# A change to a kernel

A Trainium2 kernel in raw Bass. Each change is traced through the code before it is run; then its result is given, and at the end why.

## The inputs

From the reference program:

~~~python
kernel_name = 'mk_gnn_preln_d4_gnn_r8_3b8757'
~~~

The reference program's inputs, by name, type and shape:

~~~text
x: float32 [12500, 32]
src: int32 [400000]
dst: int32 [400000]
edge_attr_3: float32 [400000, 3]
edge_attr_32: float32 [400000, 32]
edge_attr_5: float32 [400000, 5]
edge_weight1: float32 [400000, 1]
L1_gnn_Wq: float32 [32, 32]
L1_gnn_Wk: float32 [32, 32]
L1_gnn_Wv: float32 [32, 32]
L1_gnn_Wo: float32 [32, 32]
L2_gnn_W: float32 [32, 32]
L3_gnn_W: float32 [6, 8, 8]
~~~

## The kernel

This version passes the check below. Parts that the changes do not touch are left out, as marked.

~~~python
from contextlib import ExitStack
import math
import numpy as np
import concourse.bass as bass
from concourse import mybir
F32 = mybir.dt.float32
I32 = mybir.dt.int32
I16 = mybir.dt.int16
BF16 = mybir.dt.bfloat16
F32R = mybir.dt.float32r
ALU = mybir.AluOpType
ACT = mybir.ActivationFunctionType
AX_X = mybir.AxisListType.X
P = 128
D = 32
G = 4
J = 25
CH = D * J
RING = 5
LAYERS = 4
PT = 14
SH = 9
SINGLE, DIAG = 7, 3
COEFS = SINGLE + DIAG
PRODUCTS = 7
BIG = 1.0e30
FAR = -(2.0 ** 100)
H0 = 14
PE_COLS = ((7, 7, 6, 6, 6), (5, 5, 5, 5, 4), (7, 7, 6, 6, 6), (4, 4, 4, 4, 4))
PE_MAX = max(max(c) for c in PE_COLS)
BIT_BUFS = (4, 4, 4, 4)
LOOK = (4, 4, 4, 4)
TILE_BUFS = (4, 2, 4, 2)
TILE_BANKS = ((4, 5, 7, 6), (4, 5), (2, 3, 4, 5), (4, 5))
LN_EPS = 1.0e-5
Z_EPS = 1.0e-6
START = 1
H0_BUF = (0, 1, 0, 1, 2)
SPANS = (slice(0, 512), slice(512, CH))
SINGLE_ROWS, SH_ROWS = 3 * G * SINGLE, 3 * G * COEFS
SPREAD_START = PRODUCTS * (RING - 1) + START
TILE_AFTER = (0, 2, 3, 4, 5)
M_COL, Z_COL = D, D + D // 2
LAYER3_TERMS = [(0, 0), (0, 1), (1, 2), (1, 3), (2, 2), (2, 5), (3, 2), (3, 5), (4, 5), (5, 4), (6, 4)]
def gnn_kernel(nc, x_in, src_c, src_pe, dst_c, dst_p, dst_blocks, pattern_c, sh_c, wq, wk, wv, wo, w2, w3,
               c_ones, c_tri, c_group, c_iota, c_half, c_diag, c_sel, c_expand, c_mz, c_coupling, c_target, c_shift, out):
    KT = x_in.shape[1]
    NCH = src_c.shape[0]
    TURNS = NCH // RING
    PIECES = KT // PT
    N_PAD = KT * P
    GE = NCH * CH
    E = G * GE
    PC = PT * D
    H1 = KT // H0
    KEYS = PE_MAX * (NCH + 2)
    assert NCH % RING == 0 and KT % PT == 0 and all(sum(PE_COLS[l]) % b[l] == 0 for l in range(LAYERS) for b in (TILE_BUFS, BIT_BUFS))
    assert all(sum(PE_COLS[l]) % LOOK[l] == 0 and all(n <= m for n, m in zip(PE_COLS[l], PE_COLS[0])) for l in range(LAYERS))
    assert LOOK[0] == TILE_BUFS[0] and all(LOOK[l] == BIT_BUFS[l] for l in range(1, LAYERS))
    h_table = nc.dram_tensor("h_table", [N_PAD, D], F32, kind="Internal").ap()
    q_table = nc.dram_tensor("q_table", [N_PAD, D], F32, kind="Internal").ap()
    q_edges = nc.dram_tensor("q_edges", [E + N_PAD, D], F32, kind="Internal").ap()
    key_rows = nc.dram_tensor("key_rows", [NCH + 2, PE_MAX * P], I16, kind="Internal").ap()
    h0_rows = nc.dram_tensor("h0_rows", [NCH + 2, PE_MAX * P], I16, kind="Internal").ap()
    hots = nc.dram_tensor("hots", [NCH + 3, PE_MAX, P, H1 * P], BF16, kind="Internal").ap()
    keep_flat = nc.dram_tensor("keep_flat", [E], F32, kind="Internal").ap()
    keep_rows = keep_flat.rearrange("(g c k) -> c g k", g=G, c=NCH)
    sh_split = nc.dram_tensor("sh_split", [NCH, 3, G * SINGLE * CH], BF16, kind="Internal").ap()
    diag_split = nc.dram_tensor("diag_split", [NCH, 3, G * DIAG * CH], BF16, kind="Internal").ap()
    sums = nc.dram_tensor("sums", [E, D], F32, kind="Internal").ap()
    attn = nc.dram_tensor("attn", [E, 2 * D], F32, kind="Internal").ap()
# ... lines 72 to 74 left out
    with ExitStack() as ctx:
        def sb(name, shape, dt=F32):
            return ctx.enter_context(nc.sbuf_tensor(name, shape, dt))
        def sem(name):
            return ctx.enter_context(nc.semaphore(name))
        def sems(name, n=RING):
            return [sem(f"{name}{r}") for r in range(n)]
# ... lines 82 to 88 left out
        aw = sb("aw", [P, 6, PT])
        idx = sb("idx", [P, RING, J], I32)
        first_idx = sb("first_idx", [G, 1], I32)
        first_q = sb("first_q", [G, D])
# ... lines 93 to 110 left out
        one_hot_hi = work[:, 7:9, :].rearrange("p a c -> p (a c)").bitcast(BF16)[:, 0:J * KT]\
            .rearrange("p (j n) -> p j n", n=KT)
        node_work = work[:, 10:14, :].rearrange("p a c -> p (a c)")[:, 0:6 * PC].rearrange("p (a c) -> p a c", c=PC)
        h_new, nT, nt = node_work[:, 0:2, :], node_work[:, 2:4, :], node_work[:, 4:6, :]
        mx = sb("mx", [P, CH + 1])
        sh_parts = u[:, :].bitcast(BF16)[:, 0:3 * J * COEFS].rearrange("p (k e) -> p k e", k=3)
        sh_rest = d[:, 0:J * COEFS]
        shT = [row[0:SH_ROWS, h * (CH // 2):(h + 1) * (CH // 2)].bitcast(BF16) for row in (u, d, Z) for h in range(2)][0:RING]
        weighted = [qT, qh, prod, ph]
        nb_wide = work[:, 12:14, :].rearrange("p a c -> p (a c)")[:, 0:CH + 1]
        mz_parts = qh[:, 0:3 * P].rearrange("p (a m) -> p a m", m=P)
        h0_width = max(PE_COLS[1]) * P // 2
        h0_keys = [work[0:H0, k, at:at + h0_width].bitcast(I16) for k, at in ((1, 0), (2, 0), (13, CH - h0_width))]
        h0_hots = [work[:, k, at:at + h0_width].bitcast(BF16) for k, at in ((8, 0), (9, 0), (11, CH - h0_width))]
        far = work[:, 9, h0_width:h0_width + H0 * D // 2].bitcast(BF16)
        bit_hots.append(mz[:, CH - H1 * P // 2:CH].bitcast(BF16).rearrange("p (h n) -> p h n", n=P))
        bit_hots.append(nb[:, 0:H1 * P // 2].bitcast(BF16).rearrange("p (h n) -> p h n", n=P))
        spare = work[:, 13, 6 * PC - 3 * CH:CH]
        samples = spare[:, 0:RING * J].bitcast(I32)
        dst_parts = spare[:, RING * J:RING * J + 2 * J].bitcast(I32).rearrange("p (a j) -> p a j", j=J)
        dst_pairs = spare[:, RING * J + 2 * J:RING * J + 4 * J].bitcast(I16).rearrange("p (a j b) -> p a j b", j=J, b=2)
        part_mean = prod[:, KT:5 * KT].rearrange("p (a k) -> p a k", k=KT)
        part_bias = hT[:, 0:4 * KT].rearrange("p (a k) -> p a k", k=KT)
        ones, tri, shift, corner = (mx[:, k * P:(k + 1) * P] for k in range(4))
        in_block = work[:, 5:9, :].rearrange("p a c -> p (a c)")[:, 0:KT * J].rearrange("p (k j) -> p k j", j=J)
        blocks = in_block.bitcast(I32)
        node_id, end = work[:, 9, 0:KT], work[:, 2, 0:KT]
        node_id_int = work[:, 9, KT:2 * KT].bitcast(I32)
        group_ones = sb("group_ones", [P, P])
        iota = sb("iota", [P, P], I16)
        half = sb("half", [P, 3])
# ... lines 142 to 144 left out
        def stage(parts, *shape):
            n = int(np.prod(shape))
            at, staged[0] = staged[0], staged[0] + n
            flat = node_rows[0:parts, at:at + n]
            return flat if len(shape) == 1 else flat.rearrange("p (a b) -> p a b", b=shape[1])
# ... lines 150 to 171 left out
        psum = ctx.enter_context(nc.psum_tensor("psum", [P, 8 * 512], F32))
# ... lines 173 to 183 left out
        block_ready, block_gathered, end_made = sem("block_ready"), sem("block_gathered"), sem("end_made")
        rows_gathered = [sems(f"rows_gathered{a}_") for a in range(2)]
        chunk_begun = sem("chunk_begun")
        parts_ready, keys_ready, keys_stored, keys_loaded = sem("parts_ready"), sem("keys_ready"), sem("keys_stored"), sems("keys_loaded")
        h0_stored, h0_loaded, h0_hot_made = sem("h0_stored"), sems("h0_loaded", 3), sem("h0_hot_made")
        hots_zeroed, hot_stored, hot_loaded = sem("hots_zeroed"), sems("hot_stored", BIT_BUFS[0]), sems("hot_loaded", 4)
        one_hot_made, one_hot_cast, tile_ready, tile_used, picked = sem("one_hot_made"), sem("one_hot_cast"), sem("tile_ready"), sem("tile_used"), sem("picked")
        rows_used, edge_used, keep_used = sems("rows_used"), sems("edge_used"), sems("keep_used")
        outs_ready, outs_stored = sems("outs_ready"), sems("outs_stored")
# ... lines 193 to 197 left out
        sh_made, sh_stored, shT_loaded = sem("sh_made"), sem("sh_stored"), sems("shT_loaded")
        bcast_ready, weighted_ready, weighted_used = sem("bcast_ready"), sem("weighted_ready"), sem("weighted_used")
        msg_scanned = sem("msg_scanned")
        mask_made = sem("mask_made")
        step = sem("step")
        h_ready, h_stored = sem("h_ready"), sems("h_stored", 2)
        q_ready, q_stored, q_scattered = sem("q_ready"), sem("q_stored"), sem("q_scattered")
        first_loaded, first_gathered, first_stored = sem("first_loaded"), sem("first_gathered"), sem("first_stored")
        node_index_ready, node_gathered = sem("node_index_ready"), sems("node_gathered", PIECES)
        border_loaded = sem("border_loaded")
        prep_lhs, prep_ps = sem("prep_lhs"), sem("prep_ps")
        var_ready, std_ready = sem("var_ready"), sem("std_ready")
        part_in, part_exp = sem("part_in"), sem("part_exp")
        mix_in, mix_ps, mix_out = sem("mix_in"), sem("mix_ps"), sem("mix_out")
        x_ready, x_stored = sem("x_ready"), sem("x_stored")
        gather_begun, gather_written = sem("gather_begun"), sem("gather_written")
        block = ctx.enter_context(nc.Block())
        def use(l, t, more=0):
            return t + (l * TURNS + 1 + more)
        def gathers(l, t, r, more=0):
            each = 16 * (J - PE_COLS[l][r])
            return t * each + (each * (1 + more) + (16 * TURNS * (J - PE_COLS[l - 2][r]) if l >= 2 else 0))
        per_turn = [sum(c) for c in PE_COLS]
        def written(l, t, r, j):
            before = sum(TURNS * (RING * J - per_turn[k]) for k in range(l))
            return t * (RING * J - per_turn[l]) + (before + sum(J - PE_COLS[l][k] for k in range(r)) + j + START)
        tile_base = [sum(TURNS * per_turn[k] + PE_COLS[k][0] for k in range(l)) for l in range(LAYERS + 1)]
        def first_tile(l, chunk):
            return chunk // RING * per_turn[l] + sum(PE_COLS[l][0:chunk % RING])
        def tiles(l, chunk, which):
            return [first_tile(l, chunk) + q for q in which if q < PE_COLS[l][chunk % RING]]
        def place(l, i):
            chunk = max(c for c in range(3 * RING) if first_tile(l, c) <= i)
            return chunk, i - first_tile(l, chunk)
        one_hot_base = [tile_base[l] + sum(LOOK[0:l]) for l in range(LAYERS + 1)]
        def hots_of(l, t, i):
            chunk, q = place(l, i)
            c = bass.ds(chunk if t is None else t * RING + chunk, 1)
            return hots[c, PE_MAX - PE_COLS[l][chunk % RING] + q, :, :].rearrange("o p n -> (o p) n")
        def stores_of(t, i):
            n = i // BIT_BUFS[0] + 1
            return (n if t is None else t * (per_turn[0] // BIT_BUFS[0]) + n) * 16
        def loads_before(l, b):
            return sum(TURNS * per_turn[k] // BIT_BUFS[k] + (PE_COLS[k][0] + 3 * BIT_BUFS[k] - 2 - b) // BIT_BUFS[k]
                       for k in range(1, l) if b < BIT_BUFS[k])
        def loads_of(l, t, i):
            n = loads_before(l, i % BIT_BUFS[l]) + i // BIT_BUFS[l] + 1
            return (n if t is None else t * (per_turn[l] // BIT_BUFS[l]) + n) * 16
        def tile_no(base, l, t, i):
            return base[l] + i if t is None else t * per_turn[l] + (base[l] + i)
        def keys_use(l, t, chunk):
            n = l * (TURNS + (1 if chunk % RING < 2 else 0)) + chunk // RING + 1
            return n if t is None else t + n
        def h0_use(t, chunk):
            r = chunk % RING
            b = H0_BUF[r]
            n = chunk // RING * H0_BUF.count(b) + H0_BUF[0:r + 1].count(b)
            return b, n if t is None else t * H0_BUF.count(b) + n
        def h0_made(t, chunk):
            return chunk + 1 + START if t is None else t * RING + (chunk + 1 + START)
        def h0_before(t, chunk):
            r = chunk % RING
            back = min(k for k in range(1, RING + 1) if H0_BUF[r - k] == H0_BUF[r])
            return chunk - back + 1 + START if t is None else t * RING + (chunk - back + 1 + START)
        def chunk_no(l, t, r, more=0):
            return t * RING + (l * NCH + r + 1 + more)
        @block.sync
        def _(sp):
# ... lines 266 to 283 left out
            def store_h(n):
                q = n % PIECES
                sp.wait_ge(h_ready, n + 1)
                sp.dma_start(h_table[q * PT * P:(q + 1) * PT * P, :].rearrange("(k p) f -> p k f", p=P),
                             h_new[:, n % 2, :].rearrange("p (k f) -> p k f", f=D)).then_inc(h_stored[n % 2], 16)
# ... lines 289 to 293 left out
            def load_keys(l, t, chunk):
                n = PE_COLS[l][chunk % RING] * P
                c = bass.ds(chunk if t is None else t * RING + chunk, 1)
                sp.dma_start(keys[:, chunk % RING, 0:n], key_rows[c, PE_MAX * P - n:PE_MAX * P].broadcast_to([P, n]))\
                    .then_inc(keys_loaded[chunk % RING], 16)
            for l in range(LAYERS):
# ... lines 300 to 309 left out
                with sp.Fori(0, TURNS) as t:
                    for r in range(RING):
                        c = bass.ds(t * RING + r, 1)
                        sp.wait_ge(rows_used[r], use(l, t, START - 1))
                        sp.dma_start(idx[:, r, :], src_c[c].rearrange("o p j -> (o p) j")).then_inc(idx_loaded[r], 16)
                        sp.wait_ge(keep_used[r], use(l, t, START - 1))
                        for g in range(G):
# ... lines 317 to 333 left out
                        if l == 0:
                            sp.wait_ge(one_hot_made, tile_no(one_hot_base, l, t, first_tile(l, max(r - 2, 0)) + START))
                            load_keys(l, t, r + 2)
                for r in range(RING):
# ... lines 338 to 342 left out
                    last = sums_chunks[NCH - 1:NCH, D - 1:3 * D:D, (J - 1) * D:J * D]
                    sp.dma_start(border[:, :, 0:D], last.broadcast_to([P, 3, D])).then_inc(border_loaded, 16)
                for q in range(PIECES):
                    if l < LAYERS - 1:
                        store_h((l + 1) * PIECES + q)
                    if l == 0:
                        sp.wait_ge(q_ready, q + 1)
                        sp.dma_start(q_table[q * PT * P:(q + 1) * PT * P, :].rearrange("(k p) f -> p k f", p=P),
                                     node_rows[:, q * PC:(q + 1) * PC].rearrange("p (k f) -> p k f", f=D)).then_inc(q_stored, 16)
                    if l == LAYERS - 1:
                        sp.wait_ge(x_ready, q + 1)
                        sp.dma_start(out[:, q * PT:(q + 1) * PT, :], xs[:, q * PT:(q + 1) * PT, :]).then_inc(x_stored, 16)
            sp.wait_ge(x_stored, 16 * PIECES)
        @block.gpsimd
        def _(pool):
            pool.sem_inc(gather_written, START)
            for l in range(LAYERS):
                if l == 0:
                    pool.wait_ge(keep_made, 1)
                if l == 1:
                    pool.wait_ge(q_zeroed, 16 * TURNS)
                    for q in range(PIECES):
                        pool.wait_ge(q_ready, q + 1)
                        for k in range(q * PT, (q + 1) * PT):
                            nc.gpsimd.indirect_dma_start(
                                out=q_edges[:, :], out_offset=bass.IndirectOffsetOnAxis(ap=begin_row[:, k:k + 1], axis=0),
                                in_=node_rows[:, k * D:(k + 1) * D], in_offset=None).then_inc(q_scattered, 16)
                    pool.wait_ge(first_loaded, 16)
                    pool.wait_ge(q_stored, 16 * PIECES)
                    nc.gpsimd.indirect_dma_start(
                        out=first_q[:, :], out_offset=None, in_=q_table[:, :],
                        in_offset=bass.IndirectOffsetOnAxis(ap=first_idx[:, :], axis=0)).then_inc(first_gathered, 16)
                    pool.wait_ge(first_gathered, 16)
                    pool.wait_ge(q_scattered, 16 * KT)
                    pool.dma_start(q_chunks[0, 0:P:D, 0:D], first_q[:, :]).then_inc(first_stored, 16)
                for a in range(2):
                    pool.wait_ge(h_stored[a], 16 * ((PIECES * (l + 1) + 1 - a) // 2))
                pool.wait_ge(parts_ready, PIECES * (l + 1))
                with pool.Fori(0, TURNS) as t:
                    for r in range(RING):
                        pool.wait_ge(rows_used[r], use(l, t, START - 1))
                        pool.wait_ge(idx_loaded[r], use(l, t) * 16)
                        pool.sem_inc(chunk_begun, 1)
                        for j in range(J - PE_COLS[l][r]):
                            pool.wait_ge(gather_written, written(l, t, r, j))
                            pool.sem_inc(gather_begun, 1)
                            nc.gpsimd.indirect_dma_start(
                                out=rows[:, r, j * D:(j + 1) * D], out_offset=None, in_=h_table[:, :],
                                in_offset=bass.IndirectOffsetOnAxis(ap=idx[:, r, j:j + 1], axis=0),
                                engine_sem=gather_written).then_inc(rows_gathered[l % 2][r], 16)
                if l == 0:
                    pool.wait_ge(block_ready, 1)
                    for k in range(KT):
                        nc.gpsimd.indirect_dma_start(
                            out=blocks[:, k, :], out_offset=None, in_=dst_blocks[:, :],
                            in_offset=bass.IndirectOffsetOnAxis(ap=end_row[:, k:k + 1], axis=0)).then_inc(block_gathered, 16)
                    pool.wait_ge(node_index_ready, 1)
                for r in range(RING):
                    pool.wait_ge(outs_stored[r], 16 * (l + 1) * TURNS + START)
                table, width = (attn, 2 * D) if l == 1 else (sums, D)
                for k in range(KT):
                    nc.gpsimd.indirect_dma_start(
                        out=node_rows[:, k * width:(k + 1) * width], out_offset=None, in_=table[:, :],
                        in_offset=bass.IndirectOffsetOnAxis(ap=end_row[:, k:k + 1], axis=0)).then_inc(node_gathered[k // PT], 16)
        @block.scalar
        def _(act):
            for s in (*outs_stored, msg_scanned, sh_stored):
                act.sem_inc(s, START)
            def std(n):
                act.wait_ge(var_ready, n + 1)
                nc.scalar.activation(ln[:, 2, :], ln[:, 1, :], ACT.Sqrt, bias=eps[:, :], scale=1.0 / D).then_inc(std_ready, 1)
            def mix_copy(n, scale):
                act.wait_ge(mix_ps, n + 1)
                nc.scalar.activation(nT[:, 1, :], node_ps[:, 0:PC], ACT.Copy, scale=scale).then_inc(mix_out, 1)
            def store(l, t, r, chunks, width):
                act.wait_ge(outs_ready[r], use(l, t))
                act.dma_start(chunks[bass.ds(t * RING + r, 1)].rearrange("o p c -> (o p) c"),
                              outs[:, r, 0:width]).then_inc(outs_stored[r], 16)
            def cast_one_hot(l, t, i):
                if l == 0:
                    act.wait_ge(one_hot_made, tile_no(one_hot_base, l, t, i + 1 + START))
                    nc.scalar.activation(one_hots[i % LOOK[l]][:, :, :], bit_hots[i % BIT_BUFS[l]], ACT.Copy).then_inc(one_hot_cast, 1)
                    act.dma_start(hots_of(l, t, i), bit_hots[i % BIT_BUFS[l]].rearrange("p h n -> p (h n)"))\
                        .then_inc(hot_stored[i % BIT_BUFS[l]], 16)
                else:
                    act.wait_ge(hot_loaded[i % BIT_BUFS[l]], loads_of(l, t, i))
                    if t is not None or i >= LOOK[l]:
                        act.wait_ge(tile_ready, tile_no(tile_base, l, t, i + 1 - LOOK[l]))
                    nc.scalar.activation(one_hots[i % LOOK[l]][:, :, :], loaded_hots[i % BIT_BUFS[l]], ACT.Copy).then_inc(one_hot_cast, 1)
                    if t is not None or i > 0:
                        act.wait_ge(one_hot_cast, tile_no(one_hot_base, l, t, i))
                        load_hot(l, t, i + BIT_BUFS[l] - 1)
            def load_hot(l, t, i):
                b = i % BIT_BUFS[l]
                act.dma_start(loaded_hots[b].rearrange("p h n -> p (h n)"), hots_of(l, t, i)).then_inc(hot_loaded[b], 16)
            def load_first(l):
                if l == 1:
                    for b in range(BIT_BUFS[0]):
                        act.wait_ge(hot_stored[b], 16 * ((one_hot_base[1] + BIT_BUFS[0] - 1 - b) // BIT_BUFS[0]))
                    act.wait_ge(one_hot_made, one_hot_base[1] + START)
                else:
                    for b in range(4):
                        act.wait_ge(hot_loaded[b], 16 * loads_before(l, b))
                    act.wait_ge(one_hot_cast, one_hot_base[l])
                for i in range(BIT_BUFS[l]):
                    load_hot(l, None, i)
            def cast_first(l):
                if l > 0:
                    act.wait_ge(parts_ready, PIECES * (l + 1))
                for i in range(PE_COLS[l][0] + LOOK[l]):
                    cast_one_hot(l, None, i)
            def cast_next(l, t, r, which):
                for i in tiles(l, r + 1, which):
                    cast_one_hot(l, t, i + LOOK[l])
# ... lines 457 to 466 left out
            with act.Fori(0, TURNS) as t:
                act.dma_start(q_edges[bass.ds(t * (RING * P * J), RING * P * J), :].rearrange("(p r a) f -> p r (a f)", p=P, r=RING),
                              qT.unsqueeze(1).broadcast_to([P, RING, CH])).then_inc(q_zeroed, 16)
                for r in range(RING):
# ... lines 471 to 476 left out
            def load_h0(t, chunk):
                b, _ = h0_use(t, chunk)
                c = bass.ds(chunk if t is None else t * RING + chunk, 1)
                n = PE_COLS[1][chunk % RING] * P
                act.dma_start(h0_keys[b][:, 0:n], h0_rows[c, PE_MAX * P - n:PE_MAX * P].broadcast_to([H0, n])).then_inc(h0_loaded[b], 16)
            act.wait_ge(parts_ready, PIECES * 2)
# ... lines 483 to 511 left out
            with act.Fori(0, TURNS) as t:
                for r in range(RING):
                    act.wait_ge(sh_made, t * RING + (r + 1))
                    c = bass.ds(t * RING + r, 1)
                    act.dma_start(sh_split[c].rearrange("o k (p e) -> (o p) k e", p=P), sh_parts[:, :, 0:J * SINGLE]).then_inc(sh_stored, 16)
                    act.dma_start(diag_split[c].rearrange("o k (p e) -> (o p) k e", p=P),
# ... lines 518 to 530 left out
        def _(pe):
            pe.sem_inc(weighted_used, 2 + START)
            pe.sem_inc(bcast_ready, SPREAD_START)
            pe.wait_ge(prep_lhs, 1)
            nc.tensor.matmul(acc[:, 0, 0:D], w_t_wide[:, 0, :], w_t[:, 1, :], start=True, stop=True)
            nc.tensor.matmul(acc[:, 0, D:2 * D], w_t_wide[:, 1, :], w_in[:, 3, :], start=True, stop=True)
            nc.tensor.matmul(acc[:, 1, 0:6 * D], expand[:, :], w3_wide[:, :, :], start=True, stop=True).then_inc(prep_ps, 1)
            def tile_at(base, l, c, i, each):
                return base[l] + i if c is None else c * each + (base[l] + i)
            def gather_tile(l, c, i, each=None):
                b, hot = i % TILE_BUFS[l], i % LOOK[l]
                pe.wait_ge(one_hot_cast, tile_at(one_hot_base, l, c, i + 1, each or PE_COLS[l][0]))
                if c is not None or i >= TILE_BUFS[l]:
                    pe.wait_ge(tile_used, tile_at(tile_base, l, c, i + 1 - TILE_BUFS[l], each or PE_COLS[l][0]))
                if l == 1:
                    chunk, q = place(l, i)
# ... lines 547 to 550 left out
                for h1 in range(H1):
                    for part in range(2):
                        last = nc.tensor.matmul(banks[TILE_BANKS[l][b]][:, 0:H0 * D], one_hots[hot][:, h1, :],
                                                h_parts[:, part, h1 * H0 * D:(h1 + 1) * H0 * D],
                                                start=(l != 1 and h1 == 0 and part == 0), stop=(h1 == H1 - 1 and part == 1))
                last.then_inc(tile_ready, 1)
            def gather_first(l):
                pe.wait_ge(parts_ready, PIECES * (l + 1))
                for i in range(PE_COLS[l][0]):
                    gather_tile(l, None, i)
            pe.wait_ge(prep_lhs, 2)
# ... lines 562 to 571 left out
            with pe.Fori(0, TURNS) as t:
                for r in range(RING):
                    for i in tiles(0, r + 1, range(PE_MAX)):
                        gather_tile(0, t, i, per_turn[0])
            pe.wait_ge(end_made, 1)
            nc.tensor.matmul(acc[:, 0, 0:KT], shift, end, start=True, stop=False)
            nc.tensor.matmul(acc[:, 0, 1:KT], corner, end[:, 0:KT - 1], start=False, stop=True).then_inc(prep_ps, 1)
            def mix(n, weight):
                pe.wait_ge(mix_in, n + 1)
                nc.tensor.matmul(node_ps[:, 0:PC], weight[:, :], nT[:, 0, :], start=True, stop=True).then_inc(mix_ps, 1)
# ... lines 582 to 585 left out
            with pe.Fori(0, TURNS) as t:
                for r in range(RING):
                    for i in tiles(1, r + 1, range(2)):
                        gather_tile(1, t, i, per_turn[1])
                    pe.wait_ge(prod_ready, chunk_no(0, t, r))
                    pe.wait_ge(outs_ready[(r - 1) % RING], use(1, t, 0 if r else -1))
# ... lines 592 to 594 left out
                    for i in tiles(1, r + 1, range(2, PE_MAX)):
                        gather_tile(1, t, i, per_turn[1])
                    pe.wait_ge(z_ready, chunk_no(0, t, r))
                    for cols in SPANS:
# ... lines 599 to 610 left out
            def spread(t, r, n):
                pe.wait_ge(weighted_ready, t * (RING * PRODUCTS) + (r * PRODUCTS + max(n - 1, 0) + START))
                if n == 0:
                    pe.wait_ge(shT_loaded[r], t * 32 + 32)
                for cols in SPANS:
                    last = nc.tensor.matmul(bcast[n % 2][:, cols], sel[0:SH_ROWS, n, :], shT[r][:, cols], start=True, stop=True)
                last.then_inc(bcast_ready, 1)
            def couple(t, r, n):
                pe.wait_ge(weighted_ready, t * (RING * PRODUCTS) + (r * PRODUCTS + n + 1 + START))
                if n == 0:
                    pe.wait_ge(msg_scanned, t * RING + (r + START))
                for cols in SPANS:
                    last = nc.tensor.matmul(acc_wide[:, cols], bd_t[:, n, :], weighted[n % 4][:, cols],
                                            start=(n == 0), stop=(n == PRODUCTS - 1))
                last.then_inc(weighted_used, 1)
# ... lines 626 to 639 left out
        def _(v):
# ... lines 641 to 643 left out
            def link(ins):
                steps[0] += 1
                ins.then_inc(step, 1)
                v.wait_ge(step, steps[0])
            def by_edge(ap):
                return ap.rearrange("p (i j) -> p j i", j=J)
            def pairs(ap):
                return ap.rearrange("p a (n b) -> p a n b", b=2)
            def spread_over(ap, n):
                return ap.unsqueeze(2).broadcast_to([P, ap.shape[1], n])
            nc.vector.memset(bd_w2[:, :], 0.0)
# ... lines 655 to 660 left out
            def parts_of(q):
                return [h_parts[:, k, q * PC:(q + 1) * PC].rearrange("p (f k) -> p k f", f=D) for k in range(2)]
            def layer_norm(n, q):
# ... lines 664 to 669 left out
                link(nc.vector.tensor_tensor(sq, xc, xc, ALU.mult))
                nc.vector.reduce_sum(ln[:, 1, :], sq, axis=AX_X).then_inc(var_ready, 1)
                v.wait_ge(std_ready, n + 1)
                link(nc.vector.reciprocal(ln[:, 3, :], ln[:, 2, :]))
# ... lines 674 to 705 left out
            def make_one_hot(l, t, i):
                chunk, q = place(l, i)
                v.wait_ge(keys_loaded[chunk % RING], keys_use(l, t, chunk) * 16)
                by_pair = [P, H1, P // 2, 2]
                if t is not None or i >= BIT_BUFS[l]:
                    v.wait_ge(one_hot_cast, tile_no(one_hot_base, l, t, i + 1 - BIT_BUFS[l]))
                    v.wait_ge(hot_stored[i % BIT_BUFS[l]], stores_of(t, i - BIT_BUFS[l]))
                nc.vector.tensor_tensor(pairs(bit_hots[i % BIT_BUFS[l]]),
                                        pairs(keys[:, chunk % RING, q * P:(q + 1) * P].unsqueeze(1)).broadcast_to(by_pair),
                                        target[:, :, :].unsqueeze(2).broadcast_to(by_pair), ALU.is_equal).then_inc(one_hot_made, 1)
            def mask_h0(l, t, chunk):
                n = PE_COLS[l][chunk % RING]
                at = chunk * PE_MAX + PE_MAX - n
                of = h0_of[:, bass.ds(at if t is None else t * (RING * PE_MAX) + at, n)]
                nc.vector.tensor_tensor(h0_mask[:, 0:n, :], of.unsqueeze(2).broadcast_to([P, n, H0]),
                                        iota[:, 0:H0].unsqueeze(1).broadcast_to([P, n, H0]), ALU.is_equal).then_inc(mask_made, 1)
            def make_h0_hot(t, chunk):
                b, n = h0_use(t, chunk)
                v.wait_ge(h0_loaded[b], n * 16)
                w = PE_COLS[1][chunk % RING] * P
                nc.vector.tensor_scalar(h0_hots[b][0:H0, 0:w], h0_keys[b][:, 0:w], half[0:H0, 2:3], None, ALU.is_equal).then_inc(h0_hot_made, 1)
            def pick(l, t, i):
                (chunk, q), b = place(l, i), i % TILE_BUFS[l]
                if l == 1:
                    v.wait_ge(tile_ready, tile_no(tile_base, l, t, i + 1))
                    j = J - PE_COLS[l][chunk % RING] + q
                    nc.vector.reduce_max(rows[:, chunk % RING, j * D:(j + 1) * D],
                                         banks[TILE_BANKS[l][b]][:, 0:H0 * D].rearrange("p (f h) -> p f h", f=D),
                                         axis=AX_X).then_inc(tile_used, 1)
                    v.wait_ge(tile_used, tile_no(tile_base, l, t, i + 1))
                    v.sem_inc(picked, 1)
                    return
                if q == 0:
                    mask_h0(l, t, chunk)
                    v.wait_ge(mask_made, (t * RING if t is not None else 0) + (max(l - 1, 0) * (NCH + 1) + chunk + 1))
                v.wait_ge(tile_ready, tile_no(tile_base, l, t, i + 1))
                if t is not None or tile_base[l] + i > 0:
                    v.wait_ge(picked, tile_no(tile_base, l, t, i))
                nc.vector.tensor_tensor(tile_rows[:, :].rearrange("p (f h) -> p f h", f=D),
                                        banks[TILE_BANKS[l][b]][:, 0:H0 * D].rearrange("p (f h) -> p f h", f=D),
                                        h0_mask[:, q:q + 1, :].broadcast_to([P, D, H0]), ALU.mult).then_inc(tile_used, 1)
                if l == 0:
                    make_one_hot(l, t, i + TILE_BUFS[l])
                v.wait_ge(tile_used, tile_no(tile_base, l, t, i + 1))
                j = J - PE_COLS[l][chunk % RING] + q
                nc.vector.reduce_sum(rows[:, chunk % RING, j * D:(j + 1) * D], tile_rows[:, :].rearrange("p (f h) -> p f h", f=D),
                                     axis=AX_X).then_inc(picked, 1)
            def pick_first(l):
                if l == 0:
                    for i in range(TILE_BUFS[l]):
                        make_one_hot(l, None, i)
                for i in range(PE_COLS[l][0]):
                    pick(l, None, i)
            def pick_next(l, t, r, which):
                for i in tiles(l, r + 1, which):
                    pick(l, t, i)
            def wait_rows(l, t, r):
                v.wait_ge(rows_gathered[l % 2][r], gathers(l, t, r))
                v.wait_ge(picked, tile_no(tile_base, l, t, first_tile(l, r + 1)))
            v.wait_ge(weights_loaded, (5 + G) * 16)
            nc.vector.tensor_copy(sel[:, :, :].rearrange("p c m -> p (c m)"), sel_f)
# ... lines 767 to 793 left out
            nc.vector.memset(aw[:, :, :], 0.0).then_inc(prep_lhs, 1)
            def last_of(ap):
                return ap[:, CH - 1:CH]
            v.wait_ge(keys_ready, 1)
# ... lines 798 to 825 left out
                    def then(ins, r=r, at=at, t=t):
                        at[0] += 1
                        ins.then_inc(step, 1)
                        v.wait_ge(step, t * (RING * per_chunk) + (steps0 + r * per_chunk + at[0]))
# ... lines 830 to 847 left out
            A = [work[:, k, 0:KT] for k in (3, 4, 5, 6, 7, 8, 9)]
# ... lines 849 to 870 left out
            def row_of(edge):
                link(nc.vector.tensor_scalar(grp, edge, float(GE) - 0.5, None, ALU.is_gt))
                for g in range(2, G):
                    link(nc.vector.tensor_scalar(a, edge, float(g * GE) - 0.5, None, ALU.is_gt))
                    link(nc.vector.tensor_tensor(grp, grp, a, ALU.add))
                link(nc.vector.scalar_tensor_tensor(out=edge, in0=grp, scalar=-float(GE), in1=edge, op0=ALU.mult, op1=ALU.add))
                link(nc.vector.tensor_scalar(a, edge, 1.0 / CH, 0.5 / CH - 0.5, ALU.mult, ALU.add))
                link(nc.vector.tensor_scalar(a, a, 2.0 ** 23 + 2.0 ** 22, None, ALU.add))
                link(nc.vector.tensor_scalar(a, a, -(2.0 ** 23 + 2.0 ** 22), None, ALU.add))
                link(nc.vector.scalar_tensor_tensor(out=edge, in0=a, scalar=float((G - 1) * CH), in1=edge, op0=ALU.mult, op1=ALU.add))
                link(nc.vector.scalar_tensor_tensor(out=edge, in0=grp, scalar=float(CH), in1=edge, op0=ALU.mult, op1=ALU.add))
# ... lines 882 to 894 left out
            def piece(q, width=D, at=0):
                return node_rows[:, q * PT * width:(q + 1) * PT * width].rearrange("p (k f) -> p k f", f=width)[:, :, at:at + D]
            agg = nt[:, 0, :].rearrange("p (k f) -> p k f", f=D)
            part = nt[:, 1, :].rearrange("p (k f) -> p k f", f=D)
            def parts_sum(rows_of_piece, weights):
                link(nc.vector.tensor_tensor(agg, rows_of_piece, spread_over(weights[:, 0, :], D), ALU.mult))
                for g in range(3):
                    link(nc.vector.tensor_tensor(part, spread_over(weights[:, g + 1, :], D),
                                                 border[:, g:g + 1, 0:D].broadcast_to([P, PT, D]), ALU.mult))
                    link(nc.vector.tensor_tensor(agg, agg, part, ALU.add))
            def mixed(n, rows_in, rows_out):
                nc.vector.transpose(nT[:, 0, :], rows_in).then_inc(mix_in, 1)
                v.wait_ge(mix_out, n + 1)
                return nc.vector.transpose(rows_out, nT[:, 1, :])
            def add_h(summand, q):
                high, low = parts_of(q)
                whole = nT[:, 0, :].rearrange("p (k f) -> p k f", f=D)
                link(nc.vector.tensor_tensor(whole, high, low, ALU.add))
                link(nc.vector.tensor_tensor(agg, summand, whole, ALU.add))
            def node_start(l, q):
                if q == 0:
                    v.wait_ge(border_loaded, 16 * (l + 1))
                    v.wait_ge(one_hot_cast, one_hot_base[l + 1])
                v.wait_ge(node_gathered[q], 16 * PT * (l + 1))
                return xs[:, q * PT:(q + 1) * PT, :], slice(q * PT, (q + 1) * PT)
# ... lines 920 to 939 left out
            def turn_in(t, r):
                r1, more = r % RING, r // RING
                v.wait_ge(rows_gathered[1][r1], gathers(1, t, r1, more))
                v.wait_ge(picked, tile_no(tile_base, 1, t, first_tile(1, r + 1)))
                nc.vector.transpose(by_edge(hT), rows[:, r1, :]).then_inc(rows_used[r1], 1)
                v.wait_ge(edge_loaded[r1], use(1, t, more) * 16)
                nc.vector.transpose(by_edge(in_ps), edge_in[:, r1, :]).then_inc(edge_used[r1], 1)
                v.wait_ge(edge_used[r1], t + (TURNS + 1 + START + more))
# ... lines 948 to 950 left out
                def then(ins):
                    at[0] += 1
                    ins.then_inc(step, 1)
                    v.wait_ge(step, t * (RING * per_chunk1) + (steps1 + r * per_chunk1 + at[0]))
# ... lines 955 to 978 left out
            def turn_mz(t, r):
                make_h0_hot(t, r + 2)
                v.wait_ge(mz_made, chunk_no(0, t, r))
                row = outs[:, r, :].rearrange("p (j f) -> p j f", j=J)
                nc.vector.transpose(row[:, :, D:2 * D], by_edge(acc_wide)).then_inc(outs_ready[r], 1)
                v.wait_ge(outs_ready[r], use(1, t))
# ... lines 985 to 1023 left out
            def plain_chunk(l, t, r, messages, then):
                v.wait_ge(keep_loaded[r], use(l, t) * (16 * G))
                then(nc.vector.tensor_tensor_scan(acc_wide, keeps[r], messages, last_of(acc_wide), ALU.mult, ALU.add))
                v.sem_inc(keep_used[r], 1)
                v.wait_ge(outs_stored[r], t * 16 + (l * TURNS * 16 + START))
                nc.vector.transpose(outs[:, r, 0:CH], by_edge(acc_wide)).then_inc(outs_ready[r], 1)
                v.wait_ge(outs_ready[r], use(l, t))
# ... lines 1031 to 1037 left out
                    def then(ins, r=r, at=at, t=t):
                        at[0] += 1
                        ins.then_inc(step, 1)
                        v.wait_ge(step, t * (RING * per_chunk2) + (steps2 + r * per_chunk2 + at[0]))
# ... lines 1042 to 1069 left out
            def next_rows(t, r):
                r1, more = (r + 1) % RING, (r + 1) // RING
                v.wait_ge(rows_gathered[1][r1], gathers(3, t, r1, more))
                v.wait_ge(picked, tile_no(tile_base, 3, t, first_tile(3, r + 2)))
                nc.vector.transpose(by_edge(hT), rows[:, r1, :]).then_inc(rows_used[r1], 1)
                v.wait_ge(rows_used[r1], use(3, t, START + more))
            def weigh(t, r, n):
                at = r * PRODUCTS + n
                v.wait_ge(bcast_ready, t * (RING * PRODUCTS) + (at + 1 + SPREAD_START))
                v.wait_ge(weighted_used, t * (RING * PRODUCTS) + (at + START))
                nc.vector.tensor_tensor(weighted[n % 4], bcast[n % 2], hT, ALU.mult).then_inc(weighted_ready, 1)
            def tensor_product(t, r):
                ahead = tiles(3, r + 1, range(PE_MAX))
                for n in range(2, PRODUCTS):
                    if n % 2 == 0:
                        pick(3, t, ahead[n // 2 - 1])
                    weigh(t, r, n)
                for i in ahead[3:]:
                    pick(3, t, i)
                v.wait_ge(weighted_ready, t * (RING * PRODUCTS) + ((r + 1) * PRODUCTS + START))
            def scan_messages(t, r):
                v.wait_ge(weighted_used, t * (RING * PRODUCTS) + ((r + 1) * PRODUCTS + 2 + START))
                v.wait_ge(keep_loaded[r], use(3, t) * (16 * G))
                nc.vector.tensor_tensor_scan(O, keeps[r], acc_wide, last_of(O), ALU.mult, ALU.add).then_inc(msg_scanned, 1)
                v.wait_ge(msg_scanned, t * RING + (r + 1 + START))
                v.sem_inc(keep_used[r], 1)
            def turn_messages(t, r):
                v.wait_ge(outs_stored[r], t * 16 + (3 * TURNS * 16 + START))
                nc.vector.transpose(outs[:, r, 0:CH], by_edge(O)).then_inc(outs_ready[r], 1)
                v.wait_ge(outs_ready[r], use(3, t))
            v.wait_ge(rows_gathered[1][0], gathers(3, 0, 0))
            v.wait_ge(picked, tile_no(tile_base, 3, 0, first_tile(3, 1)))
            nc.vector.transpose(by_edge(hT), rows[:, 0, :]).then_inc(rows_used[0], 1)
            v.wait_ge(rows_used[0], use(3, 0, START))
# ... lines 1104 to 1127 left out
def coupling_coefficients():
    f = math.factorial
    def coefficient(j1, m1, j2, m2, j3, m3):
        if m3 != m1 + m2:
            return 0.0
        pref = (2 * j3 + 1) * f(j3 + j1 - j2) * f(j3 - j1 + j2) * f(j1 + j2 - j3) / f(j1 + j2 + j3 + 1)
        pref *= f(j3 + m3) * f(j3 - m3) * f(j1 - m1) * f(j1 + m1) * f(j2 - m2) * f(j2 + m2)
        s = 0.0
        for k in range(max(0, j2 - j3 - m1, j1 + m2 - j3), min(j1 + j2 - j3, j1 - m1, j2 + m2) + 1):
            s += (-1) ** k / (f(k) * f(j1 + j2 - j3 - k) * f(j1 - m1 - k) * f(j2 + m2 - k)
                              * f(j3 - j2 + m1 + k) * f(j3 - j1 - m2 + k))
        return math.sqrt(pref) * s
    def complex_cg(l1, l2, l3):
        C = np.zeros((2 * l1 + 1, 2 * l2 + 1, 2 * l3 + 1), np.complex128)
        for m1 in range(-l1, l1 + 1):
            for m2 in range(-l2, l2 + 1):
                if -l3 <= m1 + m2 <= l3:
                    C[m1 + l1, m2 + l2, m1 + m2 + l3] = coefficient(l1, m1, l2, m2, l3, m1 + m2)
        return C
    def to_real(l):
        q = np.zeros((2 * l + 1, 2 * l + 1), np.complex128)
        for m in range(-l, 0):
            q[l + m, l + abs(m)] = 1 / np.sqrt(2)
            q[l + m, l - abs(m)] = -1j / np.sqrt(2)
        q[l, l] = 1.0
        for m in range(1, l + 1):
            q[l + m, l + abs(m)] = (-1) ** m / np.sqrt(2)
            q[l + m, l - abs(m)] = 1j * (-1) ** m / np.sqrt(2)
        return (-1j) ** l * q
    found = []
    for l1, l2, l3 in ((0, 0, 0), (0, 1, 1), (1, 0, 1), (1, 1, 0), (1, 1, 1), (2, 1, 1)):
        C = np.einsum("ij,kl,mn,ikn->jlm", to_real(l1), to_real(l2), np.conj(to_real(l3)).T, complex_cg(l1, l2, l3)).real
        found.append(((l1, l2, l3), (C / np.linalg.norm(C)).astype(np.float32)))
    return found
def constants(KT):
# ... lines 1163 to 1200 left out
    C = cg[5][1].astype(np.float64)
# ... lines 1202 to 1224 left out
_INS = ("x_in", "src_c", "src_pe", "dst_c", "dst_p", "dst_blocks", "pattern_c", "sh_c", "wq", "wk", "wv", "wo", "w2", "w3",
        "c_ones", "c_tri", "c_group", "c_iota", "c_half", "c_diag", "c_sel", "c_expand", "c_mz", "c_coupling", "c_target", "c_shift")
def laid_out(a):
    n, e = a["x"].shape[0], a["src"].shape[0]
    KT = -(-n // (P * PT)) * PT
    NCH = e // (G * CH)
    assert NCH * G * CH == e and NCH % RING == 0
    def by_chunk(edges):
        return edges.reshape(G, NCH, D, J, -1).transpose(1, 0, 2, 3, 4).reshape(NCH, P, -1)
    dst = a["dst"]
    before = np.concatenate([np.full(1, -1, dst.dtype), dst[:-1]]).reshape(P, -1)[:, :1]
# ... lines 1236 to 1252 left out
def kernel(**inputs):
    import concourse.bacc as bacc
    from concourse.bass_utils import run_bass_kernel_spmd
    arrays = laid_out({name: np.asarray(a) for name, a in inputs.items()})
    n = inputs["x"].shape[0]
    nc = bacc.Bacc("TRN2", target_bir_lowering=False, num_devices=1)
    args = [nc.dram_tensor(name, a.shape, mybir.dt.from_np(a.dtype), kind="ExternalInput").ap() for name, a in arrays.items()]
    args.append(nc.dram_tensor("out", arrays["x_in"].shape, F32, kind="ExternalOutput").ap())
    gnn_kernel(nc, *args)
    result = run_bass_kernel_spmd(nc, [arrays], core_ids=[0])
    y = result.results[0]["out"]
    return y.transpose(1, 0, 2).reshape(-1, D)[:n]
~~~

## The check

Each version is built for the chip and then run in the instruction-level simulator with its race detector on. The run must end, and the outputs must be finite and agree with the reference within bounds. A version can fail by a data race, a semaphore race, a deadlock, NaN or inf, wrong values, a read of memory that it has not written, or a refusal by the build. The simulator fills memory that was never written with NaN and refuses most reads of bytes that still belong to an earlier tile. The race detector takes semaphore waits and drains, with what follows from them, as order. Queue order serves between TensorE's matmuls and transposes, except in the row-tile case below; on another engine it does not order a compute instruction's write after an earlier compute instruction's read, whatever the distance. It also counts as data races, when nothing orders them, two engines on one PSUM bank and 32-partition quadrant, reads included; two matmuls from different row tiles of one tiling mode into one bank and quadrant; and two Pool instructions in which different Q7 cores both read or both write the same 16 partitions, the cores being counted from each operand's start partition. A wait on an engine's compute instruction covers its earlier compute instructions. Most reads of SBUF or PSUM bytes last written under another tensor's name are refused, padding included.

## Change 1, to the kernel above

~~~diff
--- before.py
+++ after.py
@@ -35,6 +35,7 @@
 LN_EPS = 1.0e-5
 Z_EPS = 1.0e-6
 START = 1
+FLYING = 2
 H0_BUF = (0, 1, 0, 1, 2)
 SPANS = (slice(0, 512), slice(512, CH))
 SINGLE_ROWS, SH_ROWS = 3 * G * SINGLE, 3 * G * COEFS
@@ -210,7 +211,7 @@
         part_in, part_exp = sem("part_in"), sem("part_exp")
         mix_in, mix_ps, mix_out = sem("mix_in"), sem("mix_ps"), sem("mix_out")
         x_ready, x_stored = sem("x_ready"), sem("x_stored")
-        gather_begun, gather_written = sem("gather_begun"), sem("gather_written")
+        gather_begun = sem("gather_begun")
         block = ctx.enter_context(nc.Block())
         def use(l, t, more=0):
             return t + (l * TURNS + 1 + more)
@@ -218,9 +219,6 @@
             each = 16 * (J - PE_COLS[l][r])
             return t * each + (each * (1 + more) + (16 * TURNS * (J - PE_COLS[l - 2][r]) if l >= 2 else 0))
         per_turn = [sum(c) for c in PE_COLS]
-        def written(l, t, r, j):
-            before = sum(TURNS * (RING * J - per_turn[k]) for k in range(l))
-            return t * (RING * J - per_turn[l]) + (before + sum(J - PE_COLS[l][k] for k in range(r)) + j + START)
         tile_base = [sum(TURNS * per_turn[k] + PE_COLS[k][0] for k in range(l)) for l in range(LAYERS + 1)]
         def first_tile(l, chunk):
             return chunk // RING * per_turn[l] + sum(PE_COLS[l][0:chunk % RING])
@@ -355,7 +353,6 @@
             sp.wait_ge(x_stored, 16 * PIECES)
         @block.gpsimd
         def _(pool):
-            pool.sem_inc(gather_written, START)
             for l in range(LAYERS):
                 if l == 0:
                     pool.wait_ge(keep_made, 1)
@@ -384,12 +381,12 @@
                         pool.wait_ge(idx_loaded[r], use(l, t) * 16)
                         pool.sem_inc(chunk_begun, 1)
                         for j in range(J - PE_COLS[l][r]):
-                            pool.wait_ge(gather_written, written(l, t, r, j))
-                            pool.sem_inc(gather_begun, 1)
+                            if j >= FLYING:
+                                pool.wait_ge(rows_gathered[l % 2][r], gathers(l, t, r) - 16 * (J - PE_COLS[l][r] + FLYING - 1 - j))
+                                pool.sem_inc(gather_begun, 1)
                             nc.gpsimd.indirect_dma_start(
                                 out=rows[:, r, j * D:(j + 1) * D], out_offset=None, in_=h_table[:, :],
-                                in_offset=bass.IndirectOffsetOnAxis(ap=idx[:, r, j:j + 1], axis=0),
-                                engine_sem=gather_written).then_inc(rows_gathered[l % 2][r], 16)
+                                in_offset=bass.IndirectOffsetOnAxis(ap=idx[:, r, j:j + 1], axis=0)).then_inc(rows_gathered[l % 2][r], 16)
                 if l == 0:
                     pool.wait_ge(block_ready, 1)
                     for k in range(KT):
~~~

### Trace

1. Hunks in order.
 - Constants: `FLYING = 2` is added.
 - Semaphores: `gather_written` goes; `gather_begun` stays.
 - Helpers: `written(l, t, r, j)` goes.
 - Pool prologue: `pool.sem_inc(gather_written, START)` goes.
 - Gather loop: the wait on `gather_written` before each gather goes. For `j >= FLYING` comes a wait on `rows_gathered[l % 2][r]` at `gathers(l, t, r) - 16 * (J - PE_COLS[l][r] + FLYING - 1 - j)`, and the `gather_begun` increment moves under that `if`. The gather loses `engine_sem=gather_written` but keeps `.then_inc(rows_gathered[l % 2][r], 16)`. Buffers touched: `rows`, `idx`, `h_table`.

2. Names. `written` and `gather_written` have no remaining printed use, and the four removed places are definition, prologue, wait and `engine_sem`. `FLYING` is a Python int compared with a Python `j`, so the `if` resolves at build time. `gathers(l, t, r)` is an expression in the loop register with a constant subtracted, the same form as `use(l, t, START - 1)`. No build refusal is visible.

3. The wait values, first trip. For l=0, r=0, `PE_COLS[0][0]` is 7, so there are 18 gathers. `gathers(0, 0, 0)` = 288.
 - j=0 and j=1: issued with no wait between them.
 - j=2: 288 - 16 * (18 + 2 - 1 - 2) = 288 - 272 = 16.
 - j=3: 32. j=10: 288 - 16 * 9 = 144.
 - j=17, the last: 288 - 16 * 2 = 256.
 In general gather j waits for base + 16 * (j - 1), while j gathers of this chunk have been issued, whose full total is base + 16 * j.

4. Can the wait be unreachable? Before j=17, gathers 0 to 16 have been issued, for 272 in all, and 256 is wanted. One gather is always allowed to be outstanding. Middle trip t=1, r=0: base is 288, j=2 waits for 576 - 272 = 304 = 288 + 16. For l=2, base adds `16 * TURNS * (J - PE_COLS[0][r])`, exactly what layer 0 left on the even set; l=3 adds layer 1's on the odd set. For r=3 of layer 0, 19 gathers: j=2 waits 304 - 16 * 18 = 16, j=18 waits 304 - 32 = 272, with 288 issued. Every target is reached by gathers already issued, so these waits do not deadlock.

5. Which increments meet the wait at j=2? At that point gather 0 and gather 1 are both issued on the Pool queue, and both increment the same `rows_gathered[0][0]` by 16. The wait is for 16, out of a possible 32. Question: does something order gather 0's completion before gather 1's?
 - Between j=0 and j=1 stands no wait; the old `pool.wait_ge(gather_written, ...)` is gone, and that one tracked the engine's part of the gather, not the data.
 - Both are DMAs issued from one engine, on software descriptor generation. The Trainium skill's DMA page says that two DMAs through the same engine are not ordered, that nothing orders them across the 16 engines, and that only the full completion count tells that data has landed.
 - So 16 can be reached by gather 0 alone, by gather 1 alone, or by a mixture of their engines' +1s.
 The wait therefore has more than one set of increments that can meet it.

6. Does the ambiguity shrink later? After the wait for 16, j=2 is issued. At j=3 the wait is 32, with gathers 0, 1 and 2 issued for 48: any two of the three may supply it, or a mixture. At j=17 the wait is 256 of 272. The same holds on every chunk, turn and layer, so the condition is met by the first chunk of layer 0 already.

7. Is it harmless in data, and does that clear it? Gather j writes `rows[:, r, j * D:(j + 1) * D]`, disjoint columns, and reads `idx[:, r, j:j + 1]`. No later Pool instruction in this loop reads what the intermediate wait guards; the wait is only a throttle. The consumers, `wait_rows` and in layers 1 and 3 the direct waits on `rows_gathered[1]`, wait for the full total from `gathers`, at which every gather of the chunk has landed. So no wrong value or data race follows. But the check counts a wait that different increments can meet as a fault in itself, whatever is read behind it.

8. How is the unchanged code written against the same rule? The throttle could be fine if intermediate counts on a shared semaphore were ordinary here. The printed waits do otherwise: `h_stored` is two semaphores indexed by `n % 2`, `hot_loaded` is one per buffer, and `q_stored`, `q_scattered` and `node_gathered[k // PT]` are waited for at their full totals where several DMAs are in flight. The DMA page also calls for one semaphore per in-flight slot and warns about exactly the wait of 16 * (k + 1) with DMA k+1 flying. Nothing printed closes the suspicion of step 5.

9. Other losses with the removed waits.
 - Does gather j=1 need gather 0's Pool part to be finished? Both read `idx` from partition 0 upward, so the Q7 cores are counted from the same start; the block and node gathers run back to back with no such wait. No conflict of cores is visible.
 - Does reuse of `rows[:, r]` remain ordered? `pool.wait_ge(rows_used[r], use(l, t, START - 1))` and `pool.wait_ge(idx_loaded[r], use(l, t) * 16)` still stand before the chunk.
 - Could a left-out line wait on `gather_begun`, whose count falls by two per chunk? No printed line waits on it; left-out lines cannot be judged.

10. Weighing. The values of the new waits are attainable, the data regions are disjoint, and the final totals are unchanged. The one fault met, on the first chunk at j=2, is the wait for 16 on `rows_gathered[0][0]` with two unordered 16-increments in flight. It is structural and holds for every schedule that leaves both outstanding, which nothing prevents. The forecast is a semaphore race; the residual chance of a pass is that the detector takes software-queue gathers as completing in issue order.

Verdict before the run: it fails with a semaphore race (chance of passing: 13 in 100).

### Result

The version failed with a semaphore race.

~~~text
SemaphoreRace: Pool (I-1050) waits for semaphore $123 rows_gathered0_0 >= 16, which can be met by Pool (I-1041) (incremented it to 16) and also by Pool (I-1044) (incremented it to 32): on hardware the wait may pass after either.
~~~

## Trying a fix

Step 5 found this. The message's `rows_gathered0_0 >= 16` is the `j = 2` wait; I-1041 and I-1044 are gathers 0 and 1 of the first chunk. A repair that keeps the throttle on `rows_gathered` must wait only for complete totals: pairs do so without splitting the semaphore its consumers share.

~~~diff
--- before.py
+++ after.py
@@ -382,6 +382,6 @@
                         pool.sem_inc(chunk_begun, 1)
                         for j in range(J - PE_COLS[l][r]):
-                            if j >= FLYING:
-                                pool.wait_ge(rows_gathered[l % 2][r], gathers(l, t, r) - 16 * (J - PE_COLS[l][r] + FLYING - 1 - j))
+                            if j >= FLYING and j % FLYING == 0:
+                                pool.wait_ge(rows_gathered[l % 2][r], gathers(l, t, r) - 16 * (J - PE_COLS[l][r] - j))
                                 pool.sem_inc(gather_begun, 1)
                             nc.gpsimd.indirect_dma_start(
~~~

At `j = 2` the target becomes 288 - 16 * 16 = 32, all that gathers 0 and 1 can supply; later gathers are issued behind the wait. Each even `j` repeats this, so no partial count remains and each target is reachable. At most two gathers of a chunk fly together. The risks are a left-out wait on `gather_begun`, which now rises less often, or a fault that the removed `gather_written` had covered. Neither shows in printed lines, so a pass is likely. Chance of passing: 87 in 100.

The patched version passed the check.

The pass confirms that waiting for both issued gathers removes the race, and that the lower count of `gather_begun` blocks nothing; the patched version was not run on a chip. It cures the fault but adds more order than needed: gather 2 now waits for gather 1 too, so the sliding overlap between pairs is given up.

## Why change 1 failed

The rule comes from the message and from the Trainium skill's DMA page: DMAs on one queue need not finish in order, and DMAs in flight that share a semaphore can mix their counts. Before the change, the Pool gather loop waited on `gather_written`, and the printed waits on `rows_gathered` asked for full totals.

On a chip only the checker objects (not run): `wait_rows`, and in layers 1 and 3 the direct waits on `rows_gathered[1]`, ask for the full total from `gathers`, so an early pass only loosens the throttle.

The trace in hindsight. Steps 3, 5 and 6 decided it and hold. Step 7 rightly separated the throttle from any data fault. Step 5's remark that the old wait tracked the engine's part of the gather rests on a guess about `engine_sem`. Step 9 left open whether left-out lines wait on `gather_begun`; the patched version raises it less often still and passes. The failing result settles step 10's doubt: the detector does not take these gathers as completing in issue order. It does not test the later waits by themselves.

To carry over. When a throttle waits for a partial count of a semaphore that several DMAs in flight increment, list the issued increments at that wait: if they come to more than the wanted count and nothing orders them, the wait names no particular DMA, even where no data depends on it.
